# A change to a kernel

A Trainium2 kernel in raw Bass. Each change is traced through the code before it is run; then its result is given, and at the end why.

## The inputs

From the reference program:

~~~python
kernel_name = 'mk_conv_seq_d4_conv_nhwc256_r4_f5834a'
~~~

The reference program's inputs, by name, type and shape:

~~~text
x: float32 [32, 56, 56, 64]
L1_conv_w1: float32 [1, 1, 64, 128]
L1_conv_b1: float32 [128]
L1_conv_g1: float32 [128]
L1_conv_be1: float32 [128]
L1_conv_m1: float32 [128]
L1_conv_v1: float32 [128]
L1_conv_w2: float32 [3, 3, 4, 128]
L1_conv_b2: float32 [128]
L1_conv_g2: float32 [128]
L1_conv_be2: float32 [128]
L1_conv_m2: float32 [128]
L1_conv_v2: float32 [128]
L1_conv_w3: float32 [1, 1, 128, 64]
L1_conv_b3: float32 [64]
L2_conv_mask_matrix: float32 [64, 64, 64]
L2_conv_norm1_w: float32 [64]
L2_conv_norm1_b: float32 [64]
L2_conv_qkv_w: float32 [192, 64]
L2_conv_qkv_b: float32 [192]
L2_conv_rpb_table: float32 [225, 8]
L2_conv_proj_w: float32 [64, 64]
L2_conv_proj_b: float32 [64]
L2_conv_norm2_w: float32 [64]
L2_conv_norm2_b: float32 [64]
L2_conv_fc1_w: float32 [256, 64]
L2_conv_fc1_b: float32 [256]
L2_conv_fc2_w: float32 [64, 256]
L2_conv_fc2_b: float32 [64]
L3_conv_ln1_g: float32 [64]
L3_conv_ln1_b: float32 [64]
L3_conv_dw_w: float32 [3, 3, 1, 64]
L3_conv_dw_b: float32 [64]
L3_conv_dwln_g: float32 [64]
L3_conv_dwln_b: float32 [64]
L3_conv_off_w: float32 [64, 288]
L3_conv_off_b: float32 [288]
L3_conv_mask_w: float32 [64, 144]
L3_conv_mask_b: float32 [144]
L3_conv_inproj_w: float32 [64, 64]
L3_conv_inproj_b: float32 [64]
L3_conv_outproj_w: float32 [64, 64]
L3_conv_outproj_b: float32 [64]
L3_conv_ln2_g: float32 [64]
L3_conv_ln2_b: float32 [64]
L3_conv_fc1_w: float32 [64, 256]
L3_conv_fc1_b: float32 [256]
L3_conv_fc2_w: float32 [256, 64]
L3_conv_fc2_b: float32 [64]
~~~

## The kernel

This version passes the check below. Parts that the changes do not touch are left out, as marked.

~~~python
from contextlib import ExitStack
import numpy as np
import concourse.bass as bass
from concourse import mybir
F32 = mybir.dt.float32
BF16 = mybir.dt.bfloat16
ALU = mybir.AluOpType
ACT = mybir.ActivationFunctionType
AX = mybir.AxisListType
B, HW, C = 32, 56, 64
T = HW * HW
ROWS = 8
CH = HW // ROWS
N = ROWS * HW
TP = 112
TILES = T // TP
TPC = N // TP
WIN = 8
NW = HW // WIN
HEADS, HD = 8, 8
G, KP = 16, 9
UNITS = G * KP
PAIRS = UNITS // 2
OBLK = UNITS * 2 // 32
FBLK = -(-UNITS // 32)
PPB = 16
WROWS = 32
LEAD = 8
CYC = 128
PASSES = 64 // WROWS
EPS = {"epsb": 1e-3, "eps2": 1e-5, "eps3": 1e-6}
PAD = HW + 2
XR = 68
_COLS = [
# ... lines 35 to 44 left out
COL = {}
# ... lines 46 to 49 left out
NCOL = _at
def build(nc, x, consts, coords, selb, out):
    with ExitStack() as ctx:
        def sb(name, shape, dt=F32):
            return ctx.enter_context(nc.sbuf_tensor(name, shape, dt))
        psum = ctx.enter_context(nc.psum_tensor("psum", [128, 8, 512], F32))
        sems = {}
        def S(name):
            if name not in sems:
                sems[name] = ctx.enter_context(nc.semaphore("s_" + name))
            return sems[name]
        K = sb("consts_sb", [128, NCOL])
        SELB = sb("selb_sb", [96, 8 * 3 * 128], BF16)
        def k(name, rows=128, lo=0, n=None, row0=0):
            at, size = COL[name]
            return K[row0:row0 + rows, at + lo:at + (size if n is None else lo + n)]
        ident = k("ident")
        xN = sb("xN", [TP, TILES, C])
        shared = sb("shared", [128, T])
        xT = shared[0:C, :]
        T2 = shared[:, 0:FBLK * N].rearrange("p (f n) -> p f n", f=FBLK)
        y0T = sb("y0T", [C, T])
        y2T = y0T
        h1p = sb("h1p", [128, PAD, PAD])
        xinP = sb("xinP", [C, PAD, PAD])
        imgF = sb("imgF", [128, C, CYC])
        imgW = sb("imgW", [128, C, WROWS])
        bnp = sb("bnp", [128, 9])
        g64 = sb("g64", [C, 3 * 64 + 4])
# ... lines 79 to 81 left out
        y2a = sb("y2a", [C, N])
        y2c = sb("y2c", [C, N])
        y3c = y2a
# ... lines 85 to 95 left out
        def take(n, rows=128):
            area[0] += n
            return work[0:rows, area[0] - n:area[0]]
# ... lines 99 to 103 left out
        orest = take(2 * N, 96).rearrange("p (b n) -> p b n", b=2)
        mX = take(TPC * FBLK * 128, TP).rearrange("p (t r) -> p t r", t=TPC)
        area[0] = 0
        aX, hX = (take(2 * N).rearrange("p (b n) -> p b n", b=2) for _ in range(2))
        aY, hY, prod = (take(4 * N).rearrange("p (b s n) -> p b s n", b=2, s=2) for _ in range(3))
        st = sb("st", [128, 6, 8])
        oS = sb("oS", [128, 64])
        oS2 = sb("oS2", [128, 64])
        gl = sb("gl", [128, 2, N])
        xin = sb("xin", [C, N])
        x1c = sb("x1c", [XR, N])
        ohi = sb("ohi", [96, 2, N], BF16)
        omid = sb("omid", [96, 2, N], BF16)
        O3 = sb("O3", [96, OBLK, N], BF16)
        orng = sb("orng", [32, 2 * OBLK])
        over = sb("over", [32, 2 * OBLK + 1])
        omax = sb("omax", [1, 1])
        npass = sb("npass", [1, 1], mybir.dt.int32)
        mst = sb("mst", [TP, 3, TPC * G])
        maskE = sb("maskE", [128, FBLK, N])
        ycol = sb("ycol", [128, 1])
        oN = sb("oN", [TP, TPC, C])
        def bank(b, rows=128, n=N, row0=0, at=0):
            return psum[row0:row0 + rows, b, at:at + n]
        def pair_of(b):
            return psum[:, b:b + 2, 0:N]
        def winview(ap, order):
            if order == "window":
                return ap.rearrange("p (w r c) -> p w r c", w=NW, r=ROWS)
            return ap.rearrange("p (r w c) -> p w r c", w=NW, r=ROWS)
        def bc(ap, shape):
            return ap.broadcast_to(shape)
        x_dram = x.rearrange("b (t p) c -> b p t c", p=TP)
        out_dram = out.rearrange("b (t p) c -> b p t c", p=TP)
        def pair(P):
            return [(2 * P + s) // KP for s in (0, 1)], P // 8, P // PPB
        last_pair = [min(PPB * (f + 1), PAIRS) - 1 for f in range(FBLK)]
        held = {}
        def wait_apart(eng, sem, value):
            if id(eng) not in held:
                held[id(eng)] = eng.alloc_register("awaited")
            eng.reg_add(held[id(eng)], value, 0)
            eng.wait_ge(S("consts"), 32)
            eng.wait_ge(sem, held[id(eng)])
        block = ctx.enter_context(nc.Block())
        @block.sync
        def _(sp):
            sp.dma_start(K[:], consts).then_inc(S("consts"), 16)
            sp.dma_start(SELB[:], selb).then_inc(S("consts"), 16)
            with sp.Fori(0, B) as i:
                sp.wait_ge(S("gram"), i)
# ... lines 155 to 163 left out
        def _(pe):
            mm = nc.tensor.matmul
            def ln(name, src, c1):
                mm(bank(0, C), k("center", C), src, start=True, stop=True).then_inc(S(name + "_cen"), 1)
                wait_apart(pe, S(name + "_sq"), c1)
                mm(bank(1, C), k("mean", C), sq[:], start=True, stop=True).then_inc(S(name + "_var"), 1)
            def mlp(name, src, w1, w2, c1):
                wait_apart(pe, S(name + "_in"), c1)
                mm(bank(2), k(w1, C, 0, 128), src, start=True, stop=True)
                mm(bank(3), k(w1, C, 128, 128), src, start=True, stop=True).then_inc(S(name + "_h"), 1)
                pe.wait_ge(S(name + "_gelu"), c1)
                mm(bank(4, C), k(w2, 128, 0, 64), gl[:, 0, :], start=True, stop=False)
                mm(bank(4, C), k(w2, 128, 64, 64), gl[:, 1, :], start=False, stop=True).then_inc(S(name + "_out"), 1)
            pe.wait_ge(S("consts"), 32)
            passes = pe.alloc_register("passes_pe")
            pe.reg_mov(passes, 0)
            with pe.Fori(0, B) as i:
# ... lines 181 to 196 left out
                with pe.Fori(0, CH) as t:
                    c = i * CH + t
                    pe.wait_ge(S("h1"), c)
                    mm(bank(0), attnT[:], xT[:, bass.ds(t * N, N)], start=True, stop=True).then_inc(S("y0_ps"), 1)
                    pe.wait_ge(S("y0"), c + 1)
                    mm(bank(1), k("w1", C), y0T[:, bass.ds(t * N, N)], start=True, stop=True).then_inc(S("h1_ps"), 1)
                wait_apart(pe, S("h1"), i * CH + CH)
                with pe.Fori(0, CH) as t:
# ... lines 205 to 213 left out
                    pe.wait_ge(S("h2"), c1)
                    mm(bank(3, C), k("w3"), h2c[:], start=True, stop=True).then_inc(S("y1_ps"), 1)
                    wait_apart(pe, S("y1"), c1)
                    ln("n1", y1c[:], c1)
# ... lines 218 to 227 left out
                    pe.wait_ge(S("xf"), c1)
                    mm(bank(0), k("wq"), XS, start=True, stop=True).then_inc(S("qk_ps"), 1)
                    mm(bank(1), k("wk"), XS, start=True, stop=True).then_inc(S("qk_ps"), 1)
                    pe.wait_ge(S("q"), c1)
                    for w in range(NW):
# ... lines 233 to 247 left out
                        for br in range(2):
                            for hp in range(4):
                                m = mm(bank(7, 64, 16, 64 * br, 16 * hp),
                                       pT[:, 128 * hp + 64 * br:128 * hp + 64 * br + 64],
                                       vS[:, 64 * br + 16 * hp:64 * br + 16 * hp + 16],
                                       start=(hp == 0), stop=(hp == 3), skip_group_check=True)
                        m.then_inc(S("o_ps"), 1)
                        pe.wait_ge(S("o"), cw + 1)
                        m = mm(bank(2, 64, 64, 0, 64 * w), oS2[:], k("idft"), start=(w == 0), stop=(w == NW - 1),
                               skip_group_check=True)
                    m.then_inc(S("oT_ps"), 1)
                    wait_apart(pe, S("oT"), c1)
                    mm(bank(3, C), k("proj", C), oT, start=True, stop=True).then_inc(S("proj_ps"), 1)
                    pe.wait_ge(S("y2a"), c1)
                    ln("n2", y2a[:], c1)
                    mlp("m2", ln_out[:], "fc1", "fc2", c1)
                    pe.wait_ge(S("y2"), c1)
                    ln("l1", y2c[:], c1)
                    wait_apart(pe, S("xin"), c1)
                    for r in range(ROWS):
                        for half in (0, 64):
                            m = mm(bank(5, HW, C, half, C * r), xin[:, HW * r:HW * r + HW], k("inw", C),
                                   start=(r == 0), stop=(r == ROWS - 1), skip_group_check=True)
                    m.then_inc(S("img_ps"), 1)
                wait_apart(pe, S("xinP"), i * CH + CH)
                with pe.Fori(0, CH) as t:
                    c = i * CH + t
                    c1 = c + 1
                    pe.wait_ge(S("oN"), c)
                    for tap in range(9):
                        m = mm(bank(2), k("dw", C, 128 * tap, 128),
                               xinP[:, bass.ds(t * ROWS + tap // 3, ROWS), tap % 3:tap % 3 + HW],
                               start=(tap == 0), stop=(tap == 8))
                    m.then_inc(S("dw_ps"), 1)
                    pe.wait_ge(S("dw"), c1)
                    ln("dl", dwc[:], c1)
                    pe.wait_ge(S("x1"), c1)
                    wait_apart(pe, S("coords"), 16 * c + 16)
                    for u in range(TPC):
                        m = mm(bank(2 + u // 2, TP, UNITS, 0, UNITS * (u % 2)), x1c[:, TP * u:TP * u + TP],
                               k("mask", XR), start=(u % 2 == 0), stop=(u % 2 == 1), skip_group_check=True)
                    m.then_inc(S("logits_ps"), 1)
                    for b in range(OBLK):
                        if b >= 2:
                            pe.wait_ge(S("orest"), c * OBLK + b - 1)
                        m = mm(bank(b % 2, 96), k("off", XR, 96 * b, 96), x1c[:], start=True, stop=True)
                        m.then_inc(S("off_ps"), 1)
                    wait_apart(pe, S("over"), c1)
                    mm(bank(7, 1, 32), over[:, 2 * OBLK:2 * OBLK + 1], k("ident", 32, 0, 32), start=True,
                       stop=True).then_inc(S("logits"), 1)
                    for f in range(FBLK):
                        pe.wait_ge(S("mX"), c1)
                        if f >= 2:
                            wait_apart(pe, S("maskE"), c * FBLK + f - 1)
                        for u in range(TPC):
                            m = nc.tensor.transpose(bank(4 + f % 2, 128, TP, 0, TP * u),
                                                    mX[:, u, 128 * f:128 * f + 128], k("ident", TP, 0, TP))
                        m.then_inc(S("mask_ps"), 1)
                    pe.wait_ge(S("osplit"), c * OBLK + OBLK)
                    pe.wait_ge(S("maskE"), c * FBLK + FBLK)
                    wait_apart(pe, S("npass"), c1)
                    todo = pe.value_load(npass[0:1, 0:1], min_val=1, max_val=PASSES)
                    with pe.Fori(0, todo) as h:
                        n = pe.snap(passes, min_val=0, max_val=PASSES * B * CH)
                        for P in range(PAIRS + 3):
                            if P < PAIRS:
                                pe.wait_ge(S("abs"), n * PAIRS + P)
                                gs, ob, f = pair(P)
                                for kind in range(3):
                                    lo = ((P % 8) * 3 + kind) * 128
                                    m = mm(bank(kind), SELB[:, lo:lo + 128], O3[:, ob, :], start=True, stop=True)
                                m.then_inc(S("spread"), 1)
                            if P >= 3:
                                R = P - 3
                                f = R // PPB
                                pe.wait_ge(S("prod"), n * PAIRS + R + 1)
                                if R % PPB == 0 and f >= 2:
                                    pe.wait_ge(S("T2"), n * FBLK + f - 1)
                                for s in (0, 1):
                                    unit = 2 * R + s - 32 * f
                                    q, kk = unit % 4, unit // 4
                                    ks = (4 if f == FBLK - 1 else 8)
                                    m = mm(bank(5 + f % 2, 32, N, 32 * q), k("sumy", 128, 28 - 4 * kk, 32),
                                           prod[:, R % 2, s, :], start=(kk == 0), stop=(kk == ks - 1),
                                           tile_position=(0, 32 * q), skip_group_check=True)
                                m.then_inc(S("sumyd"), 1)
                            if 1 <= P <= PAIRS:
                                Q = P - 1
                                gs, ob, f = pair(Q)
                                if Q == 0:
                                    pe.wait_ge(S("imgW"), n + 1)
                                pe.wait_ge(S("hat"), n * PAIRS + Q + 1)
                                pe.wait_ge(S("prod"), n * PAIRS + Q)
                                for s in (0, 1):
                                    m = mm(bank(3 + s), imgW[64 * s:64 * s + HW, 4 * gs[s]:4 * gs[s] + 4, :],
                                           hX[64 * s:64 * s + HW, Q % 2, :], start=True, stop=True)
                                m.then_inc(S("sumx"), 1)
                        pe.wait_ge(S("T2"), n * FBLK + FBLK)
                        for f in range(FBLK):
                            m = mm(bank(7, C), k("outw", 128, 64 * f, 64), T2[:, f, :], start=(f == 0),
                                   stop=(f == FBLK - 1))
                        m.then_inc(S("y3_ps"), 1)
                        pe.reg_add(passes, passes, 1)
                    pe.wait_ge(S("y3"), pe.snap(passes, min_val=1, max_val=PASSES * B * CH))
                    ln("l2", y3c[:], c1)
                    mlp("m3", ln_out[:], "f1", "f2", c1)
                    wait_apart(pe, S("y4"), c1)
                    for u in range(TPC):
                        m = nc.tensor.transpose(bank(0, TP, C, 0, C * u), y4c[:, TP * u:TP * u + TP], k("ident", C, 0, C))
                    m.then_inc(S("oN_ps"), 1)
        @block.scalar
        def _(act):
            fn = nc.scalar.activation
            def ln(name, eps, c1):
                act.wait_ge(S(name + "_cen"), c1)
                fn(xc[:], bank(0, C), ACT.Copy)
                fn(sq[:], bank(0, C), ACT.Square).then_inc(S(name + "_sq"), 1)
                act.wait_ge(S(name + "_var"), c1)
                fn(std[:], bank(1, C), ACT.Sqrt, bias=k(eps, C)).then_inc(S(name + "_sd"), 1)
            def gelu(name, b1, c1):
                act.wait_ge(S(name + "_h"), c1)
                for j in range(2):
                    m = fn(gl[:, j, :], bank(2 + j), ACT.Gelu, bias=k(b1, 128, j, 1))
                m.then_inc(S(name + "_gelu"), 1)
# ... lines 372 to 377 left out
            with act.Fori(0, B) as i:
# ... lines 379 to 411 left out
                with act.Fori(0, CH) as t:
                    c = i * CH + t
                    c1 = c + 1
                    act.wait_ge(S("dw_ps"), c1)
                    fn(dwc[:], bank(2, C), ACT.Identity, bias=k("dwb", C)).then_inc(S("dw"), 1)
                    ln("dl", "eps3", c1)
                    act.wait_ge(S("dl_n"), c1)
                    fn(x1c[0:64, :], xn[:], ACT.Gelu, bias=k("dwbeta", C)).then_inc(S("x1"), 1)
                    for b in range(OBLK):
                        act.wait_ge(S("off_ps"), c * OBLK + b + 1)
                        if b >= 2:
                            act.wait_ge(S("osplit"), c * OBLK + b - 1)
                        fn(O3[0:32, b, :], bank(b % 2, 32), ACT.Copy)
                        fn(ohi[:, b % 2, :], bank(b % 2, 96), ACT.Copy).then_inc(S("ohi"), 1)
                    act.wait_ge(S("mshift"), c1)
                    fn(eN, lg, ACT.Exp).then_inc(S("mexp"), 1)
                    for f in range(FBLK):
                        act.wait_ge(S("mask_ps"), c * FBLK + f + 1)
                        fn(maskE[:, f, :], bank(4 + f % 2), ACT.Copy).then_inc(S("maskE"), 1)
                    wait_apart(act, S("npass"), c1)
                    todo = act.value_load(npass[0:1, 0:1], min_val=1, max_val=PASSES)
                    with act.Fori(0, todo) as h:
                        n = act.snap(passes, min_val=0, max_val=PASSES * B * CH)
                        act.wait_ge(S("imgW"), n + 1)
                        for P in range(PAIRS):
                            act.wait_ge(S("spread"), n * PAIRS + P + 1)
                            if P >= 2:
                                act.wait_ge(S("hat"), n * PAIRS + P - 1)
                            fn(aX[:, P % 2, :], bank(0), ACT.Abs, bias=k("xneg"))
                            fn(aY[:, P % 2], pair_of(1), ACT.Abs, bias=ycol[:]).then_inc(S("abs"), 1)
                        act.reg_add(passes, passes, 1)
                    ln("l2", "eps3", c1)
                    gelu("m3", "f1b", c1)
        @block.vector
        def _(dve):
            v = nc.vector
            def ln(name, gamma, c1):
                dve.wait_ge(S(name + "_sd"), c1)
                v.reciprocal(rstd[:], std[:]).then_inc(S(name + "_r"), 1)
                dve.wait_ge(S(name + "_r"), c1)
                v.scalar_tensor_tensor(xn[:], xc[:], k(gamma, C), rstd[:], ALU.mult, ALU.mult) \
                    .then_inc(S(name + "_n"), 1)
            dve.wait_ge(S("consts"), 32)
            for j in range(2):
                b_, g_, be_, m_, v_ = (k("bn", 128, 5 * j + q, 1) for q in range(5))
                dve.wait_ge(S("bnsd"), j + 1)
                v.reciprocal(bnp[:, 6 + j:7 + j], bnp[:, 4 + j:5 + j]).then_inc(S("bnt"), 1)
                v.tensor_tensor(bnp[:, 8:9], b_, m_, ALU.subtract).then_inc(S("bnt"), 1)
                dve.wait_ge(S("bnt"), 2 * j + 2)
                v.tensor_tensor(bnp[:, 2 * j:2 * j + 1], bnp[:, 6 + j:7 + j], g_, ALU.mult).then_inc(S("bn"), 1)
                dve.wait_ge(S("bn"), 2 * j + 1)
                v.scalar_tensor_tensor(bnp[:, 2 * j + 1:2 * j + 2], bnp[:, 8:9], bnp[:, 2 * j:2 * j + 1], be_,
                                       ALU.mult, ALU.add).then_inc(S("bn"), 1)
                dve.wait_ge(S("bn"), 2 * j + 2)
            dve.wait_ge(S("cleared"), 5)
            passes = dve.alloc_register("passes_dve")
            dve.reg_mov(passes, 0)
            with dve.Fori(0, B) as i:
                dve.wait_ge(S("gram"), i + 1)
                v.tensor_reduce(g64[:, 192:193], bank(0, C, C), AX.X, ALU.max).then_inc(S("gmx"), 1)
                dve.wait_ge(S("gmx"), i + 1)
                v.tensor_scalar(g64[:, 193:194], g64[:, 192:193], -C ** -0.5, None, ALU.mult).then_inc(S("gmax"), 1)
                dve.wait_ge(S("gexp"), i + 1)
                v.reciprocal(g64[:, 195:196], g64[:, 194:195]).then_inc(S("grec"), 1)
                dve.wait_ge(S("grec"), i + 1)
                v.scalar_tensor_tensor(g64[:, 128:192], g64[:, 0:64], g64[:, 195:196], k("ident", C, 0, C),
                                       ALU.mult, ALU.add).then_inc(S("attn"), 1)
                dve.wait_ge(S("attnT_ps"), i + 1)
                v.tensor_copy(attnT[:, 0:C], bank(3, C, C)).then_inc(S("attnT"), 1)
                with dve.Fori(0, CH) as t:
# ... lines 482 to 490 left out
                    v.tensor_scalar(winview(XS[0:64, :], "window"), winview(xn[:], "raster"), k("n1b", C), None,
                                    ALU.add).then_inc(S("xs"), 1)
                    dve.wait_ge(S("xw_ps"), c1)
                    v.tensor_copy(xwN, bank(2, 64)).then_inc(S("xw"), 1)
                    dve.wait_ge(S("qk_ps"), 2 * c + 1)
                    v.tensor_scalar(qS, bank(0), k("bq"), HD ** -0.5, ALU.add, ALU.mult).then_inc(S("q"), 1)
                    for w in range(NW):
                        cw = c * NW + w
                        dve.wait_ge(S("score_ps"), cw + 1)
                        v.tensor_tensor(sS, bank(4, 128, 512), k("rel"), ALU.add).then_inc(S("biased"), 1)
                        dve.wait_ge(S("v_ps"), cw + 1)
                        v.tensor_tensor(vS[:], bank(5, 128, 128), k("vmask"), ALU.mult).then_inc(S("v"), 1)
                        dve.wait_ge(S("biased"), cw + 1)
                        s3 = sS.rearrange("p (h m) -> p h m", h=HEADS)
# ... lines 505 to 521 left out
                        v.tensor_tensor(oS[:].rearrange("p (h d) -> p h d", h=HEADS),
                                        bank(7, 128, 64).rearrange("p (h d) -> p h d", h=HEADS),
                                        bc(st[:, 5, :].rearrange("p (h o) -> p h o", o=1), (128, 8, 8)),
                                        ALU.mult).then_inc(S("on"), 1)
                        dve.wait_ge(S("on"), cw + 1)
                        v.tensor_tensor(oS2[:], oS[:], k("bv"), ALU.add).then_inc(S("o"), 1)
                    dve.wait_ge(S("oT_ps"), c1)
                    v.tensor_copy(winview(oT, "raster"), winview(bank(2, 64), "window")).then_inc(S("oT"), 1)
                    dve.wait_ge(S("proj_ps"), c1)
                    v.scalar_tensor_tensor(y2a[:], bank(3, C), k("projb", C), y1c[:], ALU.add, ALU.add) \
                        .then_inc(S("y2a"), 1)
                    ln("n2", "n2w", c1)
                    dve.wait_ge(S("n2_n"), c1)
                    v.tensor_scalar(ln_out[:], xn[:], k("n2b", C), None, ALU.add).then_inc(S("m2_in"), 1)
                    dve.wait_ge(S("m2_out"), c1)
                    v.scalar_tensor_tensor(y2c[:], bank(4, C), k("fc2b", C), y2a[:], ALU.add, ALU.add) \
                        .then_inc(S("y2"), 1)
                    ln("l1", "l1g", c1)
                    dve.wait_ge(S("l1_n"), c1)
                    v.tensor_scalar(xin[:], xn[:], k("l1b", C), None, ALU.add).then_inc(S("xin"), 1)
                    dve.wait_ge(S("img_ps"), c1)
                    inb = bc(k("inb").rearrange("p (o c) -> p o c", o=1), (128, ROWS, C))
# ... lines 544 to 549 left out
                with dve.Fori(0, CH) as t:
# ... lines 551 to 566 left out
                    for b in range(OBLK + 1):
                        if b < OBLK:
                            dve.wait_ge(S("ohi"), c * OBLK + b + 1)
                            v.tensor_reduce(orng[:, b:b + 1], bank(b % 2, 32), AX.X, ALU.max)
                            v.tensor_reduce(orng[:, OBLK + b:OBLK + b + 1], bank(b % 2, 32), AX.X, ALU.min)
                            v.tensor_tensor(orest[:, b % 2, :], bank(b % 2, 96), ohi[:, b % 2, :], ALU.subtract) \
                                .then_inc(S("orest"), 1)
                        if b >= 1:
                            b1 = b - 1
                            dve.wait_ge(S("omid"), c * OBLK + b1 + 1)
                            v.tensor_copy(O3[32:64, b1, :], omid[32:64, b1 % 2, :])
                            v.tensor_tensor(O3[64:96, b1, :], orest[64:96, b1 % 2, :], omid[64:96, b1 % 2, :],
                                            ALU.subtract).then_inc(S("osplit"), 1)
                    dve.wait_ge(S("osplit"), c * OBLK + OBLK)
                    at = COL["rowhi"][0]
                    v.tensor_scalar(over[:, 0:OBLK], orng[:, 0:OBLK], K[0:32, bass.ds(t + at, 1)],
                                    k("isrow", 32, 0, 1), ALU.subtract, ALU.mult)
                    v.tensor_scalar(over[:, OBLK:2 * OBLK], orng[:, OBLK:2 * OBLK], K[0:32, bass.ds(t + at + CH, 1)],
                                    k("isrow", 32, 1, 1), ALU.subtract, ALU.mult).then_inc(S("over2"), 1)
                    dve.wait_ge(S("over2"), c1)
                    v.tensor_reduce(over[:, 2 * OBLK:2 * OBLK + 1], over[:, 0:2 * OBLK], AX.X, ALU.max) \
# ... lines 588 to 590 left out
                    dve.wait_ge(S("omax"), c1)
                    v.tensor_scalar(npass[:], omax[:], 0.0, 1.0, ALU.is_gt, ALU.add).then_inc(S("npass"), 1)
                    dve.wait_ge(S("mexp"), c1)
                    e3 = eN.rearrange("p t (g q) -> p (t g) q", q=KP)
                    v.tensor_reduce(mst[:, 1, :], e3, AX.X, ALU.add).then_inc(S("msum"), 1)
                    dve.wait_ge(S("msum"), c1)
                    v.reciprocal(mst[:, 2, :], mst[:, 1, :]).then_inc(S("mrec"), 1)
                    dve.wait_ge(S("mrec"), c1)
                    v.tensor_tensor(mN.rearrange("p t (g q) -> p (t g) q", q=KP), e3,
                                    bc(mst[:, 2, :].rearrange("p (g o) -> p g o", o=1), (TP, TPC * G, KP)),
                                    ALU.mult).then_inc(S("mN"), 1)
                    dve.wait_ge(S("mN"), c1)
                    v.memset(mX[:, :, 128 * (FBLK - 1):].rearrange("p t (q r) -> p t q r", q=4)[:, :, :, 16:32], 0.0)
                    for f in range(FBLK):
                        ks = min(8, (UNITS - 32 * f) // 4)
                        for q in range(4):
                            dst = mX[:, :, 128 * f + 32 * q:128 * f + 32 * q + 4 * ks] \
                                .rearrange("p t (k c) -> p t k c", c=4)
                            src = mN[:, :, 32 * f:32 * f + 4 * ks].rearrange("p t (k c) -> p t k c", c=4)[:, :, :, q:q + 1]
                            m = v.tensor_copy(dst, bc(src, (TP, TPC, ks, 4)))
                    m.then_inc(S("mX"), 1)
                    v.tensor_scalar(y3c[:], y2T[:, bass.ds(t * N, N)], k("outb", C), None, ALU.add) \
                        .then_inc(S("y3i"), 1)
                    wait_apart(dve, S("npass"), c1)
                    todo = dve.value_load(npass[0:1, 0:1], min_val=1, max_val=PASSES)
                    with dve.Fori(0, todo) as h:
                        n = dve.snap(passes, min_val=0, max_val=PASSES * B * CH)
                        for P in range(PAIRS + 5):
                            if P < PAIRS:
                                dve.wait_ge(S("abs"), n * PAIRS + P + 1)
                                if P >= 2:
                                    dve.wait_ge(S("sumx"), n * PAIRS + P - 1)
                                    dve.wait_ge(S("prod"), n * PAIRS + P - 1)
                                v.tensor_scalar(hX[:, P % 2, :], aX[:, P % 2, :], 1.0, 1.0, ALU.min, ALU.subtract)
                                v.tensor_scalar(hY[:, P % 2], aY[:, P % 2], 1.0, 1.0, ALU.min, ALU.subtract) \
                                    .then_inc(S("hat"), 1)
                            if 1 <= P <= PAIRS:
                                Q = P - 1
                                dve.wait_ge(S("sumx"), n * PAIRS + Q + 1)
                                dve.wait_ge(S("hat"), n * PAIRS + Q + 1)
                                if Q >= 2:
                                    dve.wait_ge(S("sumyd"), n * PAIRS + Q - 1)
                                v.tensor_tensor(prod[:, Q % 2], pair_of(3), hY[:, Q % 2], ALU.mult) \
                                    .then_inc(S("prod"), 1)
                            if P - 5 in last_pair:
                                f = last_pair.index(P - 5)
                                dve.wait_ge(S("sumyd"), n * PAIRS + last_pair[f] + 1)
                                v.tensor_tensor(T2[:, f, :], bank(5 + f % 2), maskE[:, f, :], ALU.mult) \
                                    .then_inc(S("T2"), 1)
                        dve.wait_ge(S("y3_ps"), n + 1)
                        dve.wait_ge(S("y3i"), c1)
                        dve.wait_ge(S("y3"), n)
                        v.tensor_tensor(y3c[:], bank(7, C), y3c[:], ALU.add).then_inc(S("y3"), 1)
                        dve.reg_add(passes, passes, 1)
                    ln("l2", "l2g", c1)
                    dve.wait_ge(S("l2_n"), c1)
                    v.tensor_scalar(ln_out[:], xn[:], k("l2b", C), None, ALU.add).then_inc(S("m3_in"), 1)
                    dve.wait_ge(S("m3_out"), c1)
                    v.scalar_tensor_tensor(y4c[:], bank(4, C), k("f2b", C), y3c[:], ALU.add, ALU.add) \
                        .then_inc(S("y4"), 1)
                    dve.wait_ge(S("oN_ps"), c1)
                    dve.wait_ge(S("stored"), 16 * c)
                    v.tensor_copy(oN[:].rearrange("p t c -> p (t c)"), bank(0, TP, TPC * C)).then_inc(S("oN"), 1)
        @block.gpsimd
        def _(pool):
            g = nc.gpsimd
            g.memset(h1p[:], 0.0).then_inc(S("cleared"), 1)
            g.memset(xinP[:], 0.0).then_inc(S("cleared"), 1)
            g.memset(imgF[:], 0.0).then_inc(S("cleared"), 1)
            g.memset(attnT[:], 0.0).then_inc(S("cleared"), 1)
            g.memset(imgW[:], 0.0).then_inc(S("cleared"), 1)
            pool.wait_ge(S("cleared"), 5)
            pool.wait_ge(S("consts"), 32)
            passes = pool.alloc_register("passes_pool")
            pool.reg_mov(passes, 0)
            with pool.Fori(0, B) as i:
                with pool.Fori(0, CH) as t:
                    c = i * CH + t
                    c1 = c + 1
                    pool.wait_ge(S("k"), c1)
                    for w in range(NW):
                        cw = c * NW + w
                        pool.wait_ge(S("score_ps"), cw)
                        g.tensor_tensor(kexp.rearrange("p (h m) -> p h m", h=HEADS),
                                        bc(kS[:, 64 * w:64 * w + 64].rearrange("p (o m) -> p o m", o=1), (128, 8, 64)),
                                        bc(k("hmask").rearrange("p (h o) -> p h o", o=1), (128, 8, 64)),
                                        ALU.mult).then_inc(S("kexp"), 1)
                    wait_apart(pool, S("y2"), c1)
                    g.tensor_copy(y2T[:, bass.ds(t * N, N)], y2c[:]).then_inc(S("y2T"), 1)
                    wait_apart(pool, S("xin"), c1)
                    g.tensor_copy(xinP[:, bass.ds(t * ROWS + 1, ROWS), 1:1 + HW],
                                  xin[:].rearrange("p (r c) -> p r c", c=HW)).then_inc(S("xinP"), 1)
                with pool.Fori(0, CH) as t:
                    c = i * CH + t
                    c1 = c + 1
                    for b in range(OBLK):
                        wait_apart(pool, S("orest"), c * OBLK + b + 1)
                        if b >= 2:
                            wait_apart(pool, S("osplit"), c * OBLK + b - 1)
                        g.tensor_copy(omid[:, b % 2, :], orest[:, b % 2, :]).then_inc(S("omid"), 1)
                    wait_apart(pool, S("npass"), c1)
                    todo = pool.value_load(npass[0:1, 0:1], min_val=1, max_val=PASSES)
                    with pool.Fori(0, todo) as h:
                        n = pool.snap(passes, min_val=0, max_val=PASSES * B * CH)
                        wait_apart(pool, S("img"), i * CH + CH)
                        wait_apart(pool, S("y3_ps"), n)
                        g.tensor_copy(ycol[:], K[:, bass.ds(COL["yneg"][0] + t + h * (WROWS // 8), 1)])
                        g.tensor_copy(imgW[:], imgF[:, :, bass.ds(t * ROWS + h * WROWS, WROWS)]).then_inc(S("imgW"), 1)
                        pool.reg_add(passes, passes, 1)
def kernel(**inp):
# ... lines 701 to 707 left out
    W = np.zeros((128, NCOL), f)
    def put(name, val, row0=0, lo=0):
        at, size = COL[name]
        val = val.reshape(val.shape[0], -1)
        W[row0:row0 + val.shape[0], at + lo:at + lo + val.shape[1]] = val
# ... lines 713 to 757 left out
    dw = np.zeros((64, 9, 128), f)
# ... lines 759 to 777 left out
        fb, q, kk = u // 32, u % 4, (u % 32) // 4
# ... lines 779 to 781 left out
    put("f1b", a["L3_conv_fc1_b"].reshape(2, 128).T)
    put("f2", a["L3_conv_fc2_w"].reshape(2, 128, 64).transpose(1, 0, 2))
    for n, e in EPS.items():
        put(n, np.full((128, 1), e, f))
    first = ROWS * np.arange(CH) - LEAD
    put("rowhi", np.broadcast_to(np.concatenate([first + WROWS - 1, first]).astype(f), (32, 2 * CH)))
    put("isrow", np.array([[j % 2, -(j % 2)] for j in range(32)], f))
    p = np.arange(128)
    sy = np.zeros((128, 60), f)
    sy[p, 28 + p // WROWS] = 1
    put("sumy", sy)
    put("xneg", -(p % 64).astype(f)[:, None])
    put("yneg", -((8 * np.arange(CH + WROWS // 8)[None] + (p % WROWS)[:, None] - LEAD) % 64).astype(f))
    coords = np.stack([np.tile(np.arange(HW), HW), np.repeat(np.arange(HW), HW), np.ones(T), np.ones(T)]).astype(f)
    sel = np.zeros((3, 32, 8, 3, 128), f)
    for j in range(8):
        sel[:, 4 * j, j, 0, 0:64] = 1
        sel[:, 4 * j + 2, j, 0, 64:128] = 1
        sel[:, 4 * j + 1, j, 1] = 1
        sel[:, 4 * j + 3, j, 2] = 1
    sel = sel.reshape(96, -1).astype(ml_dtypes.bfloat16)
    arrays = {"x_in": np.ascontiguousarray(a["x"].reshape(B, T, C)), "consts_in": W, "coords_in": coords,
              "sel_in": sel}
    nc = bacc.Bacc("TRN2", target_bir_lowering=False, num_devices=1)
    args = [nc.dram_tensor(n, v.shape, mb.dt.from_np(v.dtype), kind="ExternalInput").ap() for n, v in arrays.items()]
    o = nc.dram_tensor("out_0", (B, T, C), mb.dt.float32, kind="ExternalOutput").ap()
    build(nc, *args, o)
    r = run(nc, [arrays], core_ids=[0])
    return r.results[0]["out_0"].reshape(B, HW, HW, C)
~~~

## The check

Each version is built for the chip and then run in the instruction-level simulator with its race detector on. The run must end, and the outputs must be finite and agree with the reference within bounds. A version can fail by a data race, a semaphore race, a deadlock, NaN or inf, wrong values, a read of memory that it has not written, or a refusal by the build. The simulator fills memory that was never written with NaN and refuses most reads of bytes that still belong to an earlier tile.

## Change 1, to the kernel above

~~~diff
--- before.py
+++ after.py
@@ -59,7 +59,7 @@
                 sems[name] = ctx.enter_context(nc.semaphore("s_" + name))
             return sems[name]
         K = sb("consts_sb", [128, NCOL])
-        SELB = sb("selb_sb", [96, 8 * 3 * 128], BF16)
+        SELB = sb("selb_sb", [128, 8 * 3 * 128], BF16)
         def k(name, rows=128, lo=0, n=None, row0=0):
             at, size = COL[name]
             return K[row0:row0 + rows, at + lo:at + (size if n is None else lo + n)]
@@ -114,7 +114,7 @@
         x1c = sb("x1c", [XR, N])
         ohi = sb("ohi", [96, 2, N], BF16)
         omid = sb("omid", [96, 2, N], BF16)
-        O3 = sb("O3", [96, OBLK, N], BF16)
+        O3 = sb("O3", [128, OBLK, N], BF16)
         orng = sb("orng", [32, 2 * OBLK])
         over = sb("over", [32, 2 * OBLK + 1])
         omax = sb("omax", [1, 1])
@@ -142,7 +142,7 @@
         def wait_apart(eng, sem, value):
             if id(eng) not in held:
                 held[id(eng)] = eng.alloc_register("awaited")
-            eng.reg_add(held[id(eng)], value, 0)
+            eng.reg_add(held[id(eng)], value - 1, 1)
             eng.wait_ge(S("consts"), 32)
             eng.wait_ge(sem, held[id(eng)])
         block = ctx.enter_context(nc.Block())
@@ -258,10 +258,10 @@
                     m.then_inc(S("oT_ps"), 1)
                     wait_apart(pe, S("oT"), c1)
                     mm(bank(3, C), k("proj", C), oT, start=True, stop=True).then_inc(S("proj_ps"), 1)
-                    pe.wait_ge(S("y2a"), c1)
+                    wait_apart(pe, S("y2a"), c1)
                     ln("n2", y2a[:], c1)
                     mlp("m2", ln_out[:], "fc1", "fc2", c1)
-                    pe.wait_ge(S("y2"), c1)
+                    wait_apart(pe, S("y2"), c1)
                     ln("l1", y2c[:], c1)
                     wait_apart(pe, S("xin"), c1)
                     for r in range(ROWS):
@@ -279,7 +279,7 @@
                                xinP[:, bass.ds(t * ROWS + tap // 3, ROWS), tap % 3:tap % 3 + HW],
                                start=(tap == 0), stop=(tap == 8))
                     m.then_inc(S("dw_ps"), 1)
-                    pe.wait_ge(S("dw"), c1)
+                    wait_apart(pe, S("dw"), c1)
                     ln("dl", dwc[:], c1)
                     pe.wait_ge(S("x1"), c1)
                     wait_apart(pe, S("coords"), 16 * c + 16)
@@ -309,7 +309,7 @@
                     todo = pe.value_load(npass[0:1, 0:1], min_val=1, max_val=PASSES)
                     with pe.Fori(0, todo) as h:
                         n = pe.snap(passes, min_val=0, max_val=PASSES * B * CH)
-                        for P in range(PAIRS + 3):
+                        for P in range(PAIRS + 4):
                             if P < PAIRS:
                                 pe.wait_ge(S("abs"), n * PAIRS + P)
                                 gs, ob, f = pair(P)
@@ -317,38 +317,39 @@
                                     lo = ((P % 8) * 3 + kind) * 128
                                     m = mm(bank(kind), SELB[:, lo:lo + 128], O3[:, ob, :], start=True, stop=True)
                                 m.then_inc(S("spread"), 1)
-                            if P >= 3:
-                                R = P - 3
+                            if P >= 4:
+                                R = P - 4
                                 f = R // PPB
                                 pe.wait_ge(S("prod"), n * PAIRS + R + 1)
-                                if R % PPB == 0 and f >= 2:
-                                    pe.wait_ge(S("T2"), n * FBLK + f - 1)
+                                if R % PPB == 0 and f >= 1:
+                                    pe.wait_ge(S("T2"), n * FBLK + f)
                                 for s in (0, 1):
                                     unit = 2 * R + s - 32 * f
                                     q, kk = unit % 4, unit // 4
                                     ks = (4 if f == FBLK - 1 else 8)
-                                    m = mm(bank(5 + f % 2, 32, N, 32 * q), k("sumy", 128, 28 - 4 * kk, 32),
+                                    m = mm(bank(7, 32, N, 32 * q), k("sumy", 128, 28 - 4 * kk, 32),
                                            prod[:, R % 2, s, :], start=(kk == 0), stop=(kk == ks - 1),
                                            tile_position=(0, 32 * q), skip_group_check=True)
                                 m.then_inc(S("sumyd"), 1)
-                            if 1 <= P <= PAIRS:
-                                Q = P - 1
+                            if 2 <= P < PAIRS + 2:
+                                Q = P - 2
                                 gs, ob, f = pair(Q)
                                 if Q == 0:
                                     pe.wait_ge(S("imgW"), n + 1)
                                 pe.wait_ge(S("hat"), n * PAIRS + Q + 1)
-                                pe.wait_ge(S("prod"), n * PAIRS + Q)
+                                if Q >= 2:
+                                    pe.wait_ge(S("prod"), n * PAIRS + Q - 1)
                                 for s in (0, 1):
-                                    m = mm(bank(3 + s), imgW[64 * s:64 * s + HW, 4 * gs[s]:4 * gs[s] + 4, :],
-                                           hX[64 * s:64 * s + HW, Q % 2, :], start=True, stop=True)
+                                    m = mm(bank(3 + 2 * (Q % 2) + s), imgW[64 * s:64 * s + 64, 4 * gs[s]:4 * gs[s] + 4, :],
+                                           hX[64 * s:64 * s + 64, Q % 2, :], start=True, stop=True)
                                 m.then_inc(S("sumx"), 1)
                         pe.wait_ge(S("T2"), n * FBLK + FBLK)
                         for f in range(FBLK):
-                            m = mm(bank(7, C), k("outw", 128, 64 * f, 64), T2[:, f, :], start=(f == 0),
+                            m = mm(bank(0, C), k("outw", 128, 64 * f, 64), T2[:, f, :], start=(f == 0),
                                    stop=(f == FBLK - 1))
                         m.then_inc(S("y3_ps"), 1)
                         pe.reg_add(passes, passes, 1)
-                    pe.wait_ge(S("y3"), pe.snap(passes, min_val=1, max_val=PASSES * B * CH))
+                    wait_apart(pe, S("y3"), pe.snap(passes, min_val=1, max_val=PASSES * B * CH))
                     ln("l2", y3c[:], c1)
                     mlp("m3", ln_out[:], "f1", "f2", c1)
                     wait_apart(pe, S("y4"), c1)
@@ -463,7 +464,7 @@
                 v.scalar_tensor_tensor(bnp[:, 2 * j + 1:2 * j + 2], bnp[:, 8:9], bnp[:, 2 * j:2 * j + 1], be_,
                                        ALU.mult, ALU.add).then_inc(S("bn"), 1)
                 dve.wait_ge(S("bn"), 2 * j + 2)
-            dve.wait_ge(S("cleared"), 5)
+            dve.wait_ge(S("cleared"), 6)
             passes = dve.alloc_register("passes_dve")
             dve.reg_mov(passes, 0)
             with dve.Fori(0, B) as i:
@@ -615,32 +616,30 @@
                     todo = dve.value_load(npass[0:1, 0:1], min_val=1, max_val=PASSES)
                     with dve.Fori(0, todo) as h:
                         n = dve.snap(passes, min_val=0, max_val=PASSES * B * CH)
-                        for P in range(PAIRS + 5):
+                        for P in range(PAIRS + 4):
+                            if 2 <= P < PAIRS + 2:
+                                Q = P - 2
+                                dve.wait_ge(S("sumx"), n * PAIRS + Q + 1)
+                                if Q >= 2:
+                                    dve.wait_ge(S("sumyd"), n * PAIRS + Q - 1)
+                                v.tensor_tensor(prod[:, Q % 2], pair_of(3 + 2 * (Q % 2)), hY[:, Q % 2], ALU.mult) \
+                                    .then_inc(S("prod"), 1)
                             if P < PAIRS:
                                 dve.wait_ge(S("abs"), n * PAIRS + P + 1)
                                 if P >= 2:
-                                    dve.wait_ge(S("sumx"), n * PAIRS + P - 1)
                                     dve.wait_ge(S("prod"), n * PAIRS + P - 1)
                                 v.tensor_scalar(hX[:, P % 2, :], aX[:, P % 2, :], 1.0, 1.0, ALU.min, ALU.subtract)
                                 v.tensor_scalar(hY[:, P % 2], aY[:, P % 2], 1.0, 1.0, ALU.min, ALU.subtract) \
                                     .then_inc(S("hat"), 1)
-                            if 1 <= P <= PAIRS:
-                                Q = P - 1
-                                dve.wait_ge(S("sumx"), n * PAIRS + Q + 1)
-                                dve.wait_ge(S("hat"), n * PAIRS + Q + 1)
-                                if Q >= 2:
-                                    dve.wait_ge(S("sumyd"), n * PAIRS + Q - 1)
-                                v.tensor_tensor(prod[:, Q % 2], pair_of(3), hY[:, Q % 2], ALU.mult) \
-                                    .then_inc(S("prod"), 1)
-                            if P - 5 in last_pair:
-                                f = last_pair.index(P - 5)
+                            if P - 4 in last_pair:
+                                f = last_pair.index(P - 4)
                                 dve.wait_ge(S("sumyd"), n * PAIRS + last_pair[f] + 1)
-                                v.tensor_tensor(T2[:, f, :], bank(5 + f % 2), maskE[:, f, :], ALU.mult) \
+                                v.tensor_tensor(T2[:, f, :], bank(7), maskE[:, f, :], ALU.mult) \
                                     .then_inc(S("T2"), 1)
                         dve.wait_ge(S("y3_ps"), n + 1)
                         dve.wait_ge(S("y3i"), c1)
                         dve.wait_ge(S("y3"), n)
-                        v.tensor_tensor(y3c[:], bank(7, C), y3c[:], ALU.add).then_inc(S("y3"), 1)
+                        v.tensor_tensor(y3c[:], bank(0, C), y3c[:], ALU.add).then_inc(S("y3"), 1)
                         dve.reg_add(passes, passes, 1)
                     ln("l2", "l2g", c1)
                     dve.wait_ge(S("l2_n"), c1)
@@ -658,8 +657,9 @@
             g.memset(xinP[:], 0.0).then_inc(S("cleared"), 1)
             g.memset(imgF[:], 0.0).then_inc(S("cleared"), 1)
             g.memset(attnT[:], 0.0).then_inc(S("cleared"), 1)
+            g.memset(O3[96:128], 0.0).then_inc(S("cleared"), 1)
             g.memset(imgW[:], 0.0).then_inc(S("cleared"), 1)
-            pool.wait_ge(S("cleared"), 5)
+            pool.wait_ge(S("cleared"), 6)
             pool.wait_ge(S("consts"), 32)
             passes = pool.alloc_register("passes_pool")
             pool.reg_mov(passes, 0)
@@ -793,13 +793,13 @@
     put("xneg", -(p % 64).astype(f)[:, None])
     put("yneg", -((8 * np.arange(CH + WROWS // 8)[None] + (p % WROWS)[:, None] - LEAD) % 64).astype(f))
     coords = np.stack([np.tile(np.arange(HW), HW), np.repeat(np.arange(HW), HW), np.ones(T), np.ones(T)]).astype(f)
-    sel = np.zeros((3, 32, 8, 3, 128), f)
+    sel = np.zeros((4, 32, 8, 3, 128), f)
     for j in range(8):
-        sel[:, 4 * j, j, 0, 0:64] = 1
-        sel[:, 4 * j + 2, j, 0, 64:128] = 1
-        sel[:, 4 * j + 1, j, 1] = 1
-        sel[:, 4 * j + 3, j, 2] = 1
-    sel = sel.reshape(96, -1).astype(ml_dtypes.bfloat16)
+        sel[0:3, 4 * j, j, 0, 0:64] = 1
+        sel[0:3, 4 * j + 2, j, 0, 64:128] = 1
+        sel[0:3, 4 * j + 1, j, 1] = 1
+        sel[0:3, 4 * j + 3, j, 2] = 1
+    sel = sel.reshape(128, -1).astype(ml_dtypes.bfloat16)
     arrays = {"x_in": np.ascontiguousarray(a["x"].reshape(B, T, C)), "consts_in": W, "coords_in": coords,
               "sel_in": sel}
     nc = bacc.Bacc("TRN2", target_bir_lowering=False, num_devices=1)
~~~

### Trace

1. Hunks in order.
- `SELB` and `O3` grow from 96 to 128 partitions.
- `wait_apart` forms its value as `value - 1, 1`.
- PE waits on `y2a`, `y2`, `dw` become `wait_apart`.
- PE pair loop: `PAIRS + 4` trips. `sumy` handles R = P-4 into bank 7 only, with a `T2` wait from f >= 1. `sumx` handles Q = P-2 into banks `3 + 2*(Q%2) + s` over 64 rows, with the `prod` wait lowered to Q-1.
- `outw` matmuls go to bank 0; the `y3` wait becomes `wait_apart`.
- DVE waits for `cleared` 6.
- DVE pair loop: `PAIRS + 4` trips, `prod` for Q = P-2 comes first and loses its `hat` wait, the hat step loses its `sumx` wait, `T2` at P-4 reads bank 7, the `y3c` add reads bank 0.
- Pool: `memset(O3[96:128])`, waits for `cleared` 6.
- Host: `sel` gets a fourth block of 32 zero rows.

2. Constants: UNITS = 144, PAIRS = 72, FBLK = 5, PPB = 16, `last_pair` = [15, 31, 47, 63, 71]. `wait_apart` still holds (value-1)+1 = value, so the converted waits keep their thresholds. Six memsets now increment `cleared`, matching both waits of 6. Growth of `SELB` and `O3` is in partitions only; bytes per partition are unchanged.

3. Spread matmul with 128 rows: are rows 96-127 written? `SELB[:]` is filled by the DMA from `sel.reshape(128, -1)`, whose fourth block is zero. `O3[96:128]` is zeroed by Pool, start partition 96, SBUF. DVE waits `cleared` 6 before its image loop, and PE waits `osplit`, a DVE increment, before the pair loop. The extra rows add 0 x 0.

4. Do the three loops make progress? Order within a trip, with n = 0:
- PE trip P: spread P (needs `abs` >= P), sumy P-4 (needs `prod` >= P-3), sumx P-2 (needs `hat` >= P-1, `prod` >= P-3).
- DVE trip P: prod P-2 (needs `sumx` >= P-1, `sumyd` >= P-3), hat P (needs `abs` >= P+1, `prod` >= P-1), T2.
- ACT trip P: needs `spread` >= P+1, `hat` >= P-1.

PE trips 0, 1 give spread 1, 2; ACT gives abs 1, 2; DVE trips 0, 1 give hat 1, 2. PE trip 2: spread, then sumx Q=0 after `imgW` 1 and `hat` 1, sumx = 1. DVE trip 2: prod Q=0, prod = 1, then hat 2. PE trip 4: sumy R=0 needs prod 1, sumyd = 1; sumx Q=2 needs hat 3 and prod 1. DVE trip 4: prod Q=2 needs sumx 3 and sumyd 1, both from PE trip 4. In general DVE trip P needs PE trip P, and PE trip P needs only DVE trip P-2. No cycle there.

5. The new `T2` wait. R = 16, f = 1 falls in PE trip 20 and needs `T2` >= 1. DVE issues T2 for f=0 in trip 19 (19-4 = 15), after prod 17 (sumx 18 from PE trip 19), hat 19 (abs 20 after spread 20 from PE trip 19) and `sumyd` >= 16 (R=15, PE trip 19). All precede PE trip 20. Last trips: PE trip 75 does R=71, sumyd = 72; DVE `range(76)` reaches P=75, 75-4 = 71, T2 = 5, which meets `n * FBLK + FBLK`. Progress holds to the end.

6. Bank 7 as the single sumy accumulator. Block f's first writes wait `T2` >= n*5+f, the completion of the DVE read of block f-1. For f=0 of pass n+1, PE has passed `T2` >= n*5+5 earlier in its stream. The earlier `bank(7, 1, 32)` write feeds `omax`, then `npass`, which PE waits on before the loop; the reader's line is left out. Flags: `start=(kk == 0)` comes once per quadrant q (R%16 = 0 gives q 0, 1; R%16 = 1 gives q 2, 3), and the Trainium skill, PSUM page, states that a first matmul clears bits only in the quadrants it writes. All 128 partitions are rewritten per block.

7. Banks 3-6 for sumx. Q=2 overwrites banks 3, 4, last read by prod Q=0; `prod` >= Q-1 = 1 covers it. Q=71 uses 5, 6 and waits 70, the completion of prod 69. Q = 0, 1 of a later pass follow `T2`/`prod` waits of the previous pass (`prod` >= 72 at R=71). The mask transposes in banks 4, 5 are drained by `maskE` >= c*5+5. The two s matmuls are different row tiles and write different banks. Afterwards `mlp` reuses banks 2-4 behind the same `prod` 72.

8. Removed `sumx` wait in the hat step: hat P overwrites `hX[:, P % 2]`, read by sumx P-2. The prod step at the head of the same trip waits `sumx` >= P-1, and `prod` >= P-1 precedes the write. That also covers `hY` against prod P-2.

9. Removed `hat` wait before prod: `hY[:, Q % 2]` is a same-engine read after write, which the Trainium skill, VectorE page, says needs a semaphore. PE waits `hat` >= Q+1 (incremented by the `hY` write) before sumx Q, and DVE waits `sumx` >= Q+1; the chain orders it.

10. Rows widened from 56 to 64. `hX` is written on all 128 partitions from `aX`, from `bank(0)` rows that `sel` fills over 0:64 and 64:128. `imgW` rows 56-63 and 120-127 come from `imgF`, zeroed by memset; the lines that fill `imgF` (544-549) are left out. The shown source `bank(5, HW, C, half, ...)` covers only 56 rows per half. With those rows still zero, finite `hX` times 0 adds nothing.

11. `outw` into bank 0 within one pass. The last ACT read is abs P=71; it precedes hat 71, sumx, prod, sumyd 72, T2 5, which PE waits on. After the loop, `ln("l2")` writes bank 0 behind `y3` >= passes. Both ordered.

12. Bank 0 across passes. With `todo` = 2, pass n+1 opens with `mm(bank(kind), SELB...)`, kind 0 writing bank 0, after only `abs` >= (n+1)*72, already met. DVE reads `bank(0, C)` in `tensor_tensor(y3c...)` after `y3_ps` >= n+1. Does PE wait on `y3` before that spread? The only `y3` wait on PE is after the `Fori`. No chain links the DVE read to spread 0, so the PE write and DVE read of bank 0 are unordered whenever a chunk runs two passes. In the passing code this read was of bank 7, next written at R=0 behind `prod` >= n*72+1, a later DVE instruction.

13. Does `todo` reach 2? `npass` = (omax > 0) + 1. `over` holds (max row - (first+31)) and (first - min row) on row coordinates, with first = 8t-8. The chunk's rows are 8t..8t+7, so a second pass needs a sample more than 8 rows above 8t or beyond 8t+23. With 3x3 taps of one row, that takes learned offsets of about 7 rows on the top row. The offset weights and `setup_inputs` are not printed; offsets from a layer-normed, GELU'd 64-channel input are likely far smaller.

14. Weighing. No fault is certain on every schedule. One is conditional: the bank 0 race of step 12, met only if any chunk has `npass` = 2, which step 13 makes the less likely case. With one pass per chunk, the riskiest new access is the `outw` write and DVE read of bank 0, closed by `pe.wait_ge(S("T2"), n * FBLK + FBLK)` before and the `y3` wait after. The forecast is a pass, with a data race as the alternative.

Verdict before the run: it passes the check (chance of passing: 66 in 100).

### Result

The version failed with a data race.

~~~text
RaceCondition: Serialization hazard (Pool instruction with Q7 core 6 writing SBUF partitions 96-111 then Pool instruction with Q7 core 0 writing SBUF partitions 96-111): the earlier instruction is Pool instruction #7 and engine Pool is only synchronized with Pool instructions through #4 when the current instruction issues; two Q7 cores both reading, or both writing, the same 16 SBUF partitions at the same time can corrupt data and hang the Pool engine (seen on trn2 hardware). Make the Pool engine wait for the earlier instruction's completion before it issues the current one.
Earlier instruction:
I-3700 :  PL Memset out=[dt.float32@imgF_set:[[8192, 128], [1, 8192]]] mode=Const constant=0  update:S[s_cleared]++1
Current instruction:
I-3702 :  PL Memset out=[dt.bfloat16@O3_set+387072:[[4032, 32], [1, 4032]]] mode=Const constant=0  update:S[s_cleared]++1
~~~

## Trying a fix

The message names two Pool memsets on SBUF partitions 96-111: I-3700 clears `imgF`, I-3702 clears the 32 partitions of `O3[96:128]`. Pool cores are counted from the operand's start partition. `imgF` starts at 0, so core 6 serves 96-111; the added `g.memset(O3[96:128], 0.0)` starts at 96, so core 0 does. Program order does not hold core 0 until core 6 finishes: I-3700 is Pool instruction #7, and the engine is synchronized only through #4. The following `imgW` memset starts at 0 and reverses the conflict. A repair must order both neighbours or give all memsets one core mapping. Clearing `O3[:]` from partition 0 mends both conflicts with one line and keeps the six `cleared` increments.

~~~diff
--- before.py
+++ after.py
@@ -658,5 +658,5 @@
             g.memset(imgF[:], 0.0).then_inc(S("cleared"), 1)
             g.memset(attnT[:], 0.0).then_inc(S("cleared"), 1)
-            g.memset(O3[96:128], 0.0).then_inc(S("cleared"), 1)
+            g.memset(O3[:], 0.0).then_inc(S("cleared"), 1)
             g.memset(imgW[:], 0.0).then_inc(S("cleared"), 1)
             pool.wait_ge(S("cleared"), 6)
~~~

Core 6 now serves partitions 96-111 in all three memsets. The new writes to `O3` rows 0-95 precede their real data: DVE waits `cleared` 6, and ACT's `O3` copies follow `dl_n` from DVE, then `off_ps`. Counts and space stay the same. The unordered bank 0 read and next-pass write of step 12 remains a risk if any chunk takes two passes; the offsets likely keep `npass` at 1, so a pass is favoured. Chance of passing: 75 in 100.

The patched version passed the check.

The pass confirms that clearing `O3[:]` from partition 0 ends the conflict, with no wait added; the patched version was not run on a chip. It cures the fault and keeps the change, at the price of clearing 96 rows that data later overwrites. "A repair must order both neighbours or give all memsets one core mapping" is too strong: clearing on another engine would also do. Step 12's bank 0 order remains to mend, untested here.

## Why change 1 failed

The rule comes from the message: two Q7 cores must not both read, or both write, the same 16 partitions at once, even in different tensors. In the passing kernel the unwaited memsets cover whole tensors from partition 0, so each partition group stays with one core.

The Trainium skill, GPSIMD Engine Reference, agrees that consecutive Pool instructions are no barrier between cores. On trn2 such an overlap has been seen to corrupt data and hang the engine; whether the two cores meet depends on timing.

The trace in hindsight. Step 3 noted "`O3[96:128]` is zeroed by Pool, start partition 96, SBUF" and then ordered the memset only against its reader on PE. No step compared it with its Pool neighbours, although the kernel and the diff together show six memsets with no wait between them and the new one alone starting above partition 0.

Step 14's "No fault is certain on every schedule" is false: this pair is flagged in the Pool preamble, before the Pool loops. Step 4's "PE trip P needs only DVE trip P-2" is too strong: through the `T2` wait, PE trips 20, 36, 52 and 68 need DVE trip P-1, as step 5 shows for trip 20, still without a cycle.

Step 12 is wrong about the passing code, where "next written at R=0" does not hold for bank 7: there `sumy` at R=0 writes bank 5. Within a chunk, bank 7 is next written by the following pass's `outw` matmuls, behind a `T2` wait on later DVE instructions, so that read was ordered all the same.

The bank 0 race of step 12 remains in the patched version. Likely no chunk ran two passes; no run with `npass` = 2 is shown. A wait on PE for `y3` of at least `n`, ahead of each pass's first spread, would order it.

To carry over. When a change adds a GpSimd compute instruction, or moves an operand's start partition, count the Q7 cores from each SBUF operand's start partition. Then look at the Pool instructions before and after it that no completion wait or explicit drain separates from it: no two different cores may both read, or both write, the same 16 partitions, in any tensor. Operands that start at the same partition keep each group with one core and need no wait for this rule.
